# A change to a kernel

A Trainium2 kernel in Tile. Each change is traced through the code before it is run; then its result is given, and at the end why.

## The inputs

From the reference program:

~~~python
kernel_name = 'mk_sandwich_d2_jaxref_r8_0720e9'
~~~

The reference program's inputs, by name, type and shape:

~~~text
L0_attn_h: float32 [2, 512, 256]
L0_attn_wq: float32 [2048, 256]
L0_attn_bq: float32 [2048]
L0_attn_wk: float32 [2048, 256]
L0_attn_bk: float32 [2048]
L0_attn_wv: float32 [2048, 256]
L0_attn_bv: float32 [2048]
L0_attn_wo: float32 [256, 2048]
L0_attn_bo: float32 [256]
L0_attn_ln_g: float32 [256]
L0_attn_ln_b: float32 [256]
L0_ffn_gate_W_packed: int32 [2048, 128]
L0_ffn_gate_scales: float32 [2048, 8]
L0_ffn_up_W_packed: int32 [2048, 128]
L0_ffn_up_scales: float32 [2048, 8]
L0_ffn_down_W_packed: int32 [256, 1024]
L0_ffn_down_scales: float32 [256, 64]
L1_attn_W_qkv: float32 [768, 256]
L1_attn_W_out: float32 [256, 256]
L1_ffn_lut: float32 [16]
L1_ffn_gate_idx: int32 [688, 256]
L1_ffn_up_idx: int32 [688, 256]
L1_ffn_down_idx: int32 [256, 688]
~~~

## The kernel

This version passes the check below.

~~~python
import math
from collections import deque
from contextlib import ExitStack
import concourse.bass as bass
import concourse.tile as tile
from concourse import mybir
from concourse._compat import with_exitstack
from concourse.masks import make_identity
F32 = mybir.dt.float32
I32 = mybir.dt.int32
F8 = mybir.dt.float8e4
U8 = mybir.dt.uint8
SIGN = 0x80808080 - (1 << 32)
REST3 = 0x1C1C1C1C
AF = mybir.ActivationFunctionType
ALU = mybir.AluOpType
P = 128
B = 2
S = 512
D = 256
NT = S // P
NK = D // P
NH = 16
HG = 2
NG = NH // HG
DK = 128
MLP = 2048
UNIT = 512
NU = MLP // UNIT
HT = 2
TU = HT * P
NUNIT = B * NT // HT
INTER = 688
NO = -(-INTER // P)
EPS = 1e-5
EPS_LIN = 1e-9
NEG = -1e30
WARM = 12
EARLY = 2
REST = INTER - (NO - 1) * P
@with_exitstack
def sandwich_kernel(
    ctx: ExitStack,
    tc: tile.TileContext,
    x: bass.AP,
    wq: bass.AP,
    wk: bass.AP,
    wv: bass.AP,
    wo: bass.AP,
    cols: bass.AP,
    bo: bass.AP,
    cos: bass.AP,
    sin: bass.AP,
    gate_p: bass.AP,
    gate_s: bass.AP,
    up_p: bass.AP,
    up_s: bass.AP,
    down_p: bass.AP,
    down_s: bass.AP,
    wqkv: bass.AP,
    wout: bass.AP,
    lut: bass.AP,
    gate_i: bass.AP,
    up_i: bass.AP,
    down_i: bass.AP,
    out: bass.AP,
):
    nc = tc.nc
    ctx.enter_context(tc.manual_schedule())
    const = ctx.enter_context(tc.tile_pool(name="const", bufs=1))
    acts = ctx.enter_context(tc.tile_pool(name="acts", bufs=4))
    small = ctx.enter_context(tc.tile_pool(name="small", bufs=6))
    fw = ctx.enter_context(tc.tile_pool(name="fw", bufs=1))
    w1 = ctx.enter_context(tc.tile_pool(name="w1", bufs=1))
    fh = ctx.enter_context(tc.tile_pool(name="fh", bufs=2))
    psum = ctx.enter_context(tc.tile_pool(name="psum", bufs=2, space=bass.MemoryType.PSUM))
    def bank(tag):
        return psum.tile([P, 512], F32, tag=tag, name=f"ps_{tag}")
    now = [0.0]
    chains = []
    behind = deque()
    def begin(chain, delay=0.0):
        chains.append([now[0] + delay, chain])
    def poll():
        while True:
            due = [c for c in chains if c[0] <= now[0]]
            if not due:
                return
            c = min(due, key=lambda c: c[0])
            wait = next(c[1], None)
            if wait is None:
                chains.remove(c)
            else:
                c[0] = now[0] + wait
    def catch_up():
        if behind:
            behind.popleft()()
    def finish_chains():
        while chains:
            now[0] = max(now[0], min(c[0] for c in chains))
            poll()
    def matmul(out, lhsT, rhs, start, stop, **more):
        nc.tensor.matmul(out, lhsT=lhsT, rhs=rhs, start=start, stop=stop, **more)
        now[0] += (math.prod(rhs.shape[1:]) / 0.6 + 5) / 1e3
    def transpose(out, in_):
        nc.tensor.transpose(out, in_, ident)
        now[0] += 0.11
    x0 = [const.tile([P, NT, D], F32, name=f"x0_{b}") for b in range(B)]
    for t in range(NT):
        nc.sync.dma_start(out=x0[0][:, t, :], in_=x[0][t * P : (t + 1) * P, :])
    cols_sb = const.tile([P, 3 * NH + 2 * NK], F32, name="cols_sb")
    nc.scalar.dma_start(out=cols_sb, in_=cols)
    cos_sb = const.tile([P, S], F32, name="cos_sb")
    sin_sb = const.tile([P, S], F32, name="sin_sb")
    bo_sb = const.tile([P, D], F32, name="bo_sb")
    lut_sb = const.tile([P, 16], F32, name="lut_sb")
    def col(kind, i):
        at = {"q": 0, "k": NH, "v": 2 * NH, "g": 3 * NH, "b": 3 * NH + NK}[kind] + i
        return cols_sb[:, at : at + 1]
    differ = const.tile([P, 8], I32, name="differ")
    mhalf = const.tile([P, NT], F32, name="mhalf")
    nc.gpsimd.memset(mhalf, -0.5)
    ident = const.tile([P, P], F32, name="ident")
    make_identity(nc, ident)
    mask = const.tile([P, S], F32, name="mask")
    def half(t, u):
        return t[:, HT * (u % 2) : HT * (u % 2) + HT, :]
    xs = [half(x0[u // 2], u) for u in range(NUNIT)]
    def stats(y, eps):
        st = small.tile([P, 6], F32, tag="st", name="st")
        mv = small.tile([P, 2], F32, tag="mv", name="mv")
        nc.vector.bn_stats(st, y)
        nc.vector.bn_aggr(mv, st)
        ve = small.tile([P, 1], F32, tag="ve", name="ve")
        nc.gpsimd.tensor_scalar(ve, mv[:, 1:2], eps, None, ALU.add)
        rstd = small.tile([P, 1], F32, tag="rstd", name="rstd")
        nc.gpsimd.tensor_tensor(rstd, ve, mhalf[:, :1], ALU.pow)
        shift = small.tile([P, 1], F32, tag="shift", name="shift")
        nc.gpsimd.tensor_scalar(shift, mv[:, 0:1], rstd, -1.0, ALU.mult, ALU.mult)
        return rstd, shift
    def add_scaled(x, y, rstd):
        nc.vector.scalar_tensor_tensor(x, y, rstd, x, ALU.mult, ALU.add)
    def norms(u, y, stage, to, eps=EPS, strided=False):
        x = [xs[u][:, j, :] for j in range(HT)]
        first = [stats(t, eps) for t in y]
        yield 4.0 if terms else 1.7
        second = []
        for j in range(HT):
            add_scaled(x[j], y[j], first[j][0])
            second.append(stats(x[j], EPS))
        yield 5.0 if terms else 2.4
        n = acts.tile([P, HT, D], F32, tag="ln", name=f"ln{stage}_{u}")
        for j in range(HT):
            rstd, shift = second[j]
            nc.scalar.activation(n[:, j, :], x[j], AF.Identity, bias=shift, scale=rstd)
        yield 2.0 if terms else 1.3
        pt = bank("t")
        for kc in range(NK):
            for j in range(HT):
                part = n[:, j, kc::NK] if strided else n[:, j, kc * P : (kc + 1) * P]
                transpose(pt[:, kc * TU + j * P : kc * TU + (j + 1) * P], part)
        nc.scalar.copy(to.rearrange("p k t -> p (k t)"), pt)
        for j in range(HT):
            nc.scalar.activation(x[j], x[j], AF.Identity, bias=first[j][1])
        yield 0.6
    FULL = NO - 1
    wg = w1.tile([P, NK, FULL * P + 64 + REST], F32, name="wg")
    wu = w1.tile([P, NK, FULL * P], F32, name="wu")
    wd = w1.tile([P, NO, D], F32, name="wd")
    terms = deque()
    def look_up_in(scratch, pieces):
        n = [to.shape[-1] for _, to in pieces]
        ix = [scratch[:, 3 + j % 2, : n[j]].bitcast(I32) for j in range(len(pieces))]
        def fetch(j):
            if j < len(pieces):
                nc.sync.dma_start(out=ix[j], in_=pieces[j][0])
        fetch(0)
        def term(j, i):
            if i == 2:
                fetch(j + 1)
            to = pieces[j][1]
            e = to if i == 0 else scratch[:, i % 3, : n[j]]
            nc.vector.tensor_scalar(
                e, ix[j], float(i), lut_sb[:, i : i + 1], ALU.is_equal, ALU.mult
            )
            if i:
                nc.gpsimd.tensor_add(to, to, e)
        terms.extend(lambda j=j, i=i: term(j, i) for j in range(len(pieces)) for i in range(16))
    def select_in(scratch, pieces):
        n = [to.shape[-1] for _, to in pieces]
        ix = [scratch[:, j % 2, : n[j]].bitcast(I32) for j in range(len(pieces))]
        words = lut_sb.bitcast(I32)
        def fetch(j):
            if j < len(pieces):
                nc.sync.dma_start(out=ix[j], in_=pieces[j][0])
        def piece(j):
            to = pieces[j][1].bitcast(I32)
            m0, m1, m2, *s = (scratch[:, 2 + i, : n[j]].bitcast(I32) for i in range(6))
            m3 = ix[j]
            def mask(m, bit):
                return lambda: nc.vector.tensor_scalar(m, ix[j], 1 << bit, None, ALU.bitwise_and)
            def pair(t, i):
                return lambda: nc.vector.tensor_scalar(
                    t,
                    m0,
                    differ[:, i : i + 1],
                    words[:, 2 * i : 2 * i + 1],
                    ALU.bitwise_and,
                    ALU.bitwise_xor,
                )
            def pick(t, m, other):
                return lambda: nc.vector.copy_predicated(t, m, other)
            def first():
                fetch(j + 1)
                nc.vector.tensor_scalar(
                    m0, ix[j], 31, 31, ALU.logical_shift_left, ALU.arith_shift_right
                )
            return [
                first, mask(m1, 1), pair(to, 0), pair(s[0], 1), pick(to, m1, s[0]),
                mask(m2, 2), pair(s[0], 2), pair(s[1], 3), pick(s[0], m1, s[1]), pick(to, m2, s[0]),
                mask(m3, 3), pair(s[0], 4), pair(s[1], 5), pick(s[0], m1, s[1]),
                pair(s[1], 6), pair(s[2], 7), pick(s[1], m1, s[2]), pick(s[0], m2, s[1]),
                pick(to, m3, s[0]),
            ]
        fetch(0)
        for j in range(len(pieces)):
            terms.extend(piece(j))
    def look_up(n):
        for _ in range(min(n, len(terms))):
            terms.popleft()()
    wg_u, wu_u, wd_u = [], [], []
    xT1 = [None] * NUNIT
    with ExitStack() as at:
        wp = at.enter_context(tc.tile_pool(name="wp", bufs=2))
        vp = at.enter_context(tc.tile_pool(name="vp", bufs=2))
        qk = at.enter_context(tc.tile_pool(name="qk", bufs=2))
        pr = at.enter_context(tc.tile_pool(name="pr", bufs=2))
        ac = at.enter_context(tc.tile_pool(name="ac", bufs=1))
        dq = at.enter_context(tc.tile_pool(name="dq", bufs=1))
        wts = {}
        def load(name, gg):
            if gg >= B * NG:
                return
            src = {"q": wq, "k": wk, "v": wv, "o": wo}[name]
            shape = [P, HG, D] if name == "o" else [P, NK, HG * DK]
            wts[name, gg] = wp.tile(shape, F32, tag=f"w{name}", name=f"w{name}_{gg}")
            nc.sync.dma_start(out=wts[name, gg], in_=src[gg % NG])
        load("q", 0)
        load("k", 0)
        nc.sync.dma_start(out=cos_sb, in_=cos)
        nc.sync.dma_start(out=sin_sb, in_=sin)
        load("v", 0)
        load("v", 1)
        nc.sync.dma_start(out=lut_sb, in_=lut.to_broadcast([P, 16]))
        load("q", 1)
        load("k", 1)
        load("o", 0)
        nc.sync.dma_start(out=bo_sb, in_=bo.to_broadcast([P, D]))
        nc.sync.dma_start(out=x0[1], in_=x[1].rearrange("(t p) d -> p t d", p=P))
        warm = bank("o")
        def warm_up(n):
            for _ in range(n):
                nc.tensor.matmul(warm[:, :P], lhsT=ident, rhs=ident, start=True, stop=True)
        warm_up(WARM)
        xTv = [ac.tile([P, NK, S], F32, name=f"xTv_{b}") for b in range(B)]
        xT0 = [ac.tile([P, NK, S], F32, name=f"xT0_{b}") for b in range(B)]
        acc = ac.tile([P, NT, D], F32, name="h")
        turned = ac.tile([P, 4, 13, 32], F32, name="turned")
        nc.gpsimd.memset(turned, 0.0)
        holder = [None]
        def first_norms(b, wait):
            n = [
                acts.tile([P, HT, D], F32, tag="ln", name=f"n0_{b}_{j}") for j in range(NT // HT)
            ]
            st = small.tile([P, NT, 6], F32, tag="st0", name="st0", bufs=2)
            mv = small.tile([P, NT, 2], F32, tag="mv0", name="mv0", bufs=2)
            ve = small.tile([P, 2, NT], F32, tag="ve0", name="ve0", bufs=2)
            rstd = small.tile([P, 2, NT], F32, tag="rstd0", name="rstd0", bufs=2)
            shift = small.tile([P, 2, NT], F32, tag="shift0", name="shift0", bufs=2)
            def factors(k, ts, scale, more):
                nc.vector.tensor_scalar(
                    ve[:, k, ts], mv[:, ts, 1], scale, more, ALU.mult, ALU.add
                )
                nc.gpsimd.tensor_tensor(rstd[:, k, ts], ve[:, k, ts], mhalf[:, ts], ALU.pow)
            def shifted(k, ts):
                nc.vector.scalar_tensor_tensor(
                    shift[:, k, ts], mv[:, ts, 0], -1.0, rstd[:, k, ts], ALU.mult, ALU.mult
                )
            def norm(k, t, to):
                nc.scalar.activation(
                    to,
                    x0[b][:, t, :],
                    AF.Identity,
                    bias=shift[:, k, t : t + 1],
                    scale=rstd[:, k, t : t + 1],
                )
            def finished(t):
                shifted(0, slice(t, t + 1))
                norm(0, t, n[t // HT][:, t % HT, :])
            def turn(pt, kc, t):
                transpose(
                    pt[:, t * P : (t + 1) * P], n[t // HT][:, t % HT, kc * P : (kc + 1) * P]
                )
            for t in range(NT):
                nc.vector.bn_stats(st[:, t, :], x0[b][:, t, :])
                nc.vector.bn_aggr(mv[:, t, :], st[:, t, :])
                factors(0, slice(t, t + 1), 1.0 + EPS, EPS * EPS)
                if t:
                    finished(t - 1)
                if wait:
                    yield wait
            pts = []
            if wait:
                finished(NT - 1)
                yield 2 * wait
            else:
                t = NT - 1
                nc.vector.tensor_scalar(
                    n[t // HT][:, t % HT, :],
                    x0[b][:, t, :],
                    mv[:, t, 0:1],
                    rstd[:, 0, t : t + 1],
                    ALU.subtract,
                    ALU.mult,
                )
                pts = [bank("t") for _ in range(NK)]
                for t in range(NT):
                    for kc in range(NK):
                        turn(pts[kc], kc, t)
                    if t + 1 < NT:
                        warm_up(2)
            for kc in range(NK):
                if wait:
                    pt = bank("t")
                    for t in range(NT):
                        turn(pt, kc, t)
                else:
                    pt = pts[kc]
                if wait or kc == 0:
                    nc.scalar.activation(
                        xT0[b][:, kc, :], pt, AF.Identity, bias=col("b", kc), scale=col("g", kc)
                    )
                else:
                    nc.vector.tensor_scalar(
                        xT0[b][:, kc, :], pt, col("g", kc), col("b", kc), ALU.mult, ALU.add
                    )
                if wait:
                    yield wait
            for kc in range(NK):
                (nc.scalar.copy if kc or wait else nc.gpsimd.tensor_copy)(
                    xTv[b][:, kc, :].rearrange("p (t a j) -> p t j a", t=NT, j=4),
                    xT0[b][:, kc, :].rearrange("p (t j a) -> p t j a", t=NT, j=4),
                )
            yield 30.0
            while holder[0] is not None:
                yield 4.0
            holder[0] = b
            every = slice(0, NT)
            factors(1, every, 1.0, EPS)
            yield 2.0
            shifted(1, every)
            yield 2.0
            for t in range(NT):
                norm(1, t, acc[:, t, :])
                nc.gpsimd.tensor_add(acc[:, t, :], acc[:, t, :], bo_sb)
                yield 3.0
        first = first_norms(0, 0.0)
        begin(first, next(first))
        nc.gpsimd.memset(mask, 0.0)
        nc.gpsimd.affine_select(
            out=mask,
            in_=mask,
            compare_op=ALU.is_ge,
            fill=NEG,
            base=S - P,
            pattern=[[-1, S]],
            channel_multiplier=1,
        )
        def dequantised(packed, scales, u, name, w):
            cs = slice(u * UNIT, (u + 1) * UNIT)
            pk = dq.tile([P, UNIT], I32, tag="pk", name=f"pk_{name}{u}")
            nc.sync.dma_start(out=pk, in_=packed[:, cs])
            sc = dq.tile([P, UNIT], F32, tag="sc", name=f"sc_{name}{u}")
            nc.sync.dma_start(
                out=sc, in_=scales[:, cs].unsqueeze(1).to_broadcast([8, P // 8, UNIT])
            )
            p8 = dq.tile([P, UNIT], U8, tag="p8", name="p8")
            c8 = dq.tile([P, 2, UNIT], U8, tag="c8", name="c8")
            t8 = dq.tile([P, UNIT], U8, tag="t8", name="t8")
            two, t = p8.bitcast(I32), t8.bitcast(I32)
            low, high = c8[:, 0, :].bitcast(I32), c8[:, 1, :].bitcast(I32)
            def bits():
                nc.vector.tensor_scalar(
                    t, two, 4, SIGN, ALU.logical_shift_left, ALU.bitwise_and
                )
                nc.vector.tensor_scalar(
                    low, two, 2, REST3, ALU.logical_shift_left, ALU.bitwise_and
                )
                nc.vector.tensor_tensor(low, low, t, ALU.bitwise_or)
                nc.vector.tensor_scalar(
                    high, two, 2, REST3, ALU.logical_shift_right, ALU.bitwise_and
                )
                nc.vector.scalar_tensor_tensor(
                    high, two, SIGN, high, ALU.bitwise_and, ALU.bitwise_or
                )
            def values():
                nc.vector.scalar_tensor_tensor(
                    w,
                    c8.bitcast(F8),
                    64.0,
                    sc.unsqueeze(1).to_broadcast([P, 2, UNIT]),
                    ALU.mult,
                    ALU.mult,
                )
            behind.extend([lambda: nc.scalar.copy(p8, pk), bits, values])
        jobs = deque()
        for u in range(NU):
            for src, sc, name, to in ((gate_p, gate_s, "g", wg_u), (up_p, up_s, "u", wu_u)):
                w = fw.tile([P, 2, UNIT], F32, name=f"w{name}{u}")
                jobs.append((src, sc, u, name, w))
                to.append(w)
        for u in range(NU):
            w = fw.tile([P, 2, UNIT], F32, name=f"wd{u}")
            jobs.append((down_p, down_s, u, "d", w))
            wd_u.append(w)
        scratch = fh.tile([P, 5, wg.shape[-1]], F32, tag="hT", name="scratch", bufs=1)
        pieces = [(src[:, kc, :], w[:, kc, :]) for w, src in ((wg, gate_i), (wu, up_i)) for kc in range(NK)]
        half_u = wu.shape[-1] // 2
        pieces[2:] = [
            tuple(t[:, at : at + half_u] for t in p) for p in pieces[2:] for at in (0, half_u)
        ]
        pieces += [
            tuple(t[:, o : o + 2, :].rearrange("p o d -> p (o d)") for t in (down_i, wd))
            for o in range(0, NO, 2)
        ]
        look_up_in(scratch, pieces[:EARLY])
        words = lut_sb.bitcast(I32).rearrange("p (i j) -> p i j", j=2)
        p_at = [0, 128, 384, 768]
        scale = 1.0 / math.sqrt(DK)
        NS = B * NH
        qT, kT, vs, pT, ps_p, yb = {}, {}, {}, {}, {}, {}
        sums = {}
        def project(kind, i, tag="mm"):
            b, h = divmod(i, NH)
            gg, hh = divmod(i, HG)
            w = wts[kind, gg]
            ps = bank(tag)
            for kc in range(NK):
                matmul(
                    ps, w[:, kc, hh * DK : (hh + 1) * DK], xT0[b][:, kc, :], kc == 0, kc == NK - 1
                )
            bias = col(kind, h)
            a = qk.tile([P, S], F32, tag="ra", name="ra")
            r = qk.tile([P, S], F32, tag="rr", name="rr")
            to = qk.tile([P, S], F32, tag=f"T{kind}", name=f"{kind}T")
            lo, hi = slice(0, 64), slice(64, 128)
            if (kind == "k") == (i > 1):
                nc.scalar.activation(a, ps, AF.Identity, bias=bias)
                nc.gpsimd.tensor_mul(a, a, cos_sb)
            else:
                nc.vector.scalar_tensor_tensor(a, ps, bias, cos_sb, ALU.add, ALU.mult)
            nc.vector.scalar_tensor_tensor(
                r[lo], ps[hi], bias[hi], sin_sb[hi], ALU.add, ALU.mult
            )
            nc.vector.scalar_tensor_tensor(
                r[hi], ps[lo], bias[lo], sin_sb[lo], ALU.add, ALU.mult
            )
            (nc.gpsimd if i > 1 or kind == "q" else nc.vector).tensor_add(to, a, r)
            (qT if kind == "q" else kT)[i] = to
        def values(gg, pair, tag="mm"):
            b = gg // NG
            if pair == 0:
                vs[gg] = vp.tile([P, NT, HG * DK], F32, tag="v", name=f"v_{gg}")
            ps = bank(tag)
            for j in range(2):
                t = 2 * pair + j
                for kc in range(NK):
                    matmul(
                        ps[:, j * TU : (j + 1) * TU],
                        xTv[b][:, kc, t * P : (t + 1) * P],
                        wts["v", gg][:, kc, :],
                        kc == 0,
                        kc == NK - 1,
                    )
            nc.scalar.copy(vs[gg][:, 2 * pair : 2 * pair + 2, :].rearrange("p t d -> p (t d)"), ps)
        def scores(i, it, ps):
            p, mn = ps_p[i]
            n = (it + 1) * P
            nc.vector.tensor_tensor_reduce(
                out=p[:, p_at[it] : p_at[it] + n],
                in0=ps,
                in1=mask[:, S - n :],
                scale=-scale,
                scalar=3e38,
                op0=ALU.add,
                op1=ALU.min,
                accum_out=mn[:, it : it + 1],
            )
        def score_matmul(i, it, ps):
            n = (it + 1) * P
            matmul(ps, qT[i][:, it * P : n], kT[i][:, :n], True, True)
        def exps(i, it):
            p, mn = ps_p[i]
            pi = p[:, p_at[it] : p_at[it] + (it + 1) * P]
            nc.scalar.activation(
                pi,
                pi,
                AF.Exp,
                bias=mn[:, it : it + 1],
                scale=-1.0,
                accum_out=sums[i][:, it : it + 1],
            )
        def turned_p(i):
            p, _ = ps_p.pop(i)
            for it in reversed(range(NT)):
                n = it + 1
                nc.vector.transpose(
                    turned[:, :, 3 * it : 3 * it + n, :].rearrange("p j t b -> p t j b"),
                    p[:, p_at[it] : p_at[it] + n * P].rearrange("p (t j a) -> p t j a", t=n, j=4),
                )
            pT[i] = pr.tile([P, 4, 13, 32], F32, tag="pT", name="pT", bufs=1)
            for j in range(4):
                nc.sync.dma_start(
                    out=pT[i][:, j].rearrange("p t b -> p (t b)"),
                    in_=turned[32 * j : 32 * j + 32].rearrange("a j t b -> a j (t b)"),
                )
        oT = {}
        def attended(i):
            gg, hh = divmod(i, HG)
            po = bank("t")
            for jt in range(NT):
                matmul(
                    po[:, jt * P :],
                    vs[gg][:, jt, hh * DK : (hh + 1) * DK],
                    pT[i][:, :, 4 * jt : 10 + jt : 3, :].rearrange("p i t b -> p t i b"),
                    jt == 0,
                    jt == NT - 1,
                )
            oT[i] = vp.tile([P, S], F32, tag="oT", name="oT")
            nc.scalar.activation(oT[i], po, AF.Identity, bias=col("v", i % NH))
        def projected_out(i):
            b, h = divmod(i, NH)
            gg, hh = divmod(i, HG)
            if h == 0:
                yb[b] = [bank("o") for _ in range(NT // 2)]
            for t in range(NT):
                matmul(
                    yb[b][t // 2][:, (t % 2) * D : (t % 2 + 1) * D],
                    oT[i][:, t * P : (t + 1) * P],
                    wts["o", gg][:, hh, :],
                    h == 0 and t % 2 == 0,
                    h == NH - 1,
                    skip_group_check=True,
                )
        def attention_sums(b):
            for t2 in range(NT // 2):
                h = acc[:, 2 * t2 : 2 * t2 + 2, :].rearrange("p t d -> p (t d)")
                nc.vector.tensor_add(h, h, yb[b][t2])
        def after_attention(b):
            yield 0.5
            for u in (2 * b, 2 * b + 1):
                xT1[u] = late.get("lw", acts).tile(
                    [P, NK, TU], F32, tag="xT1", name=f"xT1_{u}", bufs=2
                )
                y = [half(acc, u)[:, j, :] for j in range(HT)]
                yield from norms(u, y, 1, xT1[u], strided=True)
            holder[0] = None
        hT1 = {}
        def ffn_hidden(u):
            if u % 2 == 0:
                hT1[u] = fh.tile([P, MLP // P, TU], F32, tag="hT", name=f"hT_{u}", bufs=1)
            else:
                hT1[u] = late["lw"].tile([P, MLP // P, TU], F32, tag="hTb", name=f"hT_{u}")
            nc_u = UNIT // P
            for c2 in range(0, MLP // P, 2):
                pg, pu = bank("mm"), bank("s")
                for ps, ws in ((pg, wg_u), (pu, wu_u)):
                    if ps is pu:
                        yield
                    for j in range(2):
                        q, r = divmod(c2 + j, nc_u)
                        for kc in range(NK):
                            matmul(
                                ps[:, j * TU : (j + 1) * TU],
                                ws[q][:, kc, r * P : (r + 1) * P],
                                xT1[u][:, kc, :],
                                kc == 0,
                                kc == NK - 1,
                            )
                ge = fh.tile([P, 2 * TU], F32, tag="ge", name="ge")
                nc.scalar.activation(ge, pg, AF.Gelu_apprx_tanh)
                nc.vector.tensor_mul(
                    hT1[u][:, c2 : c2 + 2, :].rearrange("p c t -> p (c t)"), ge, pu
                )
                yield
        def ffn_out(u):
            po = bank("o")
            for t in range(HT):
                for c in range(MLP // P):
                    jc, nib = divmod(c, 2)
                    matmul(
                        po[:, t * D : (t + 1) * D],
                        hT1[u][:, c, t * P : (t + 1) * P],
                        wd_u[jc // 2][:, nib, (jc % 2) * D : (jc % 2 + 1) * D],
                        c == 0,
                        c == MLP // P - 1,
                    )
                    if c % 4 == 3 and (t, c) != (HT - 1, MLP // P - 1):
                        yield
            begin(after_ffn(u, po))
            yield
        def after_ffn(u, po):
            xT2[u] = late["lp"].tile([P, NK, TU], F32, tag="xT2", name=f"xT2_{u}", bufs=1)
            yield from norms(u, [po[:, j * D : (j + 1) * D] for j in range(HT)], 2, xT2[u])
            yield from linear_attention(u)
        xT2, late = {}, {}
        def slot(i):
            b, h = divmod(i, NH)
            g2, odd = divmod(i, HG)
            if odd == 0:
                load("v", g2 + 2)
                load("o", g2)
            else:
                load("q", (i + 3) // 2)
                load("k", (i + 3) // 2)
            if i == 4:
                nc.vector.tensor_tensor(differ, words[:, :, 0], words[:, :, 1], ALU.bitwise_xor)
            if i == NH + 2:
                attention_sums(0)
                begin(after_attention(0))
            now_in, done = i < NS, not (jobs or behind)
            if now_in:
                ps_p[i] = (
                    pr.tile([P, 1280], F32, tag="p", name="p"),
                    small.tile([P, NT], F32, tag="mn", name="mn"),
                )
                sums[i] = small.tile([P, NT], F32, tag="sm", name="sm")
                s3 = bank("s")
                score_matmul(i, 3, s3)
                scores(i, 3, s3)
                s2 = bank("s")
                score_matmul(i, 2, s2[:, :384])
                score_matmul(i, 0, s2[:, 384:])
                scores(i, 2, s2[:, :384])
                exps(i, 3)
                scores(i, 0, s2[:, 384:])
                s1 = bank("t")
                score_matmul(i, 1, s1[:, :256])
                scores(i, 1, s1[:, :256])
                exps(i, 2)
                exps(i, 0)
                exps(i, 1)
            catch_up()
            if i < NS - 2:
                look_up(i > 0)
            else:
                assert not terms
            for kind in "qk":
                if (kind, i) == ("q", 0):
                    pass
                elif i + 1 < NS:
                    project(kind, i + 1)
                elif i <= NS:
                    next(main)
                    next(main)
                if kind == "q" and jobs and i % 2 == 0 and i >= 2:
                    dequantised(*jobs.popleft())
                if kind == ("q" if i else "k"):
                    if now_in:
                        rs = small.tile([P, NT], F32, tag="rs", name="rs")
                        nc.vector.reciprocal(rs, sums[i])
            if now_in:
                p, _ = ps_p[i]
                for it in reversed(range(NT)):
                    pi = p[:, p_at[it] : p_at[it] + (it + 1) * P]
                    nc.scalar.mul(pi, pi, rs[:, it : it + 1])
            if 2 <= i < NS + 2:
                projected_out(i - 2)
            if i == 0:
                values(0, 1, "t")
            elif i == 1:
                values(1, 1, "t")
            if 1 <= i < NS + 1:
                attended(i - 1)
            poll()
            if now_in:
                turned_p(i)
            if i < NS - HG:
                if i != 1:
                    values(i // 2 + 1, odd)
            elif i <= NS:
                next(main)
                next(main)
            poll()
            if i < NS - 2:
                look_up(done)
            catch_up()
        project("q", 0)
        project("k", 0)
        values(0, 0, "t")
        project("q", 1, "o")
        begin(first_norms(1, 6.0), 60.0)
        main = ffn_hidden(0)
        for i in range(NS + 2):
            slot(i)
        attention_sums(1)
        begin(after_attention(1))
    lw = late["lw"] = ctx.enter_context(tc.tile_pool(name="lw", bufs=1))
    lp = late["lp"] = ctx.enter_context(tc.tile_pool(name="lp", bufs=2))
    gp = ctx.enter_context(tc.tile_pool(name="gp", bufs=2))
    ones = lw.tile([P, TU], F32, name="ones")
    nc.gpsimd.memset(ones, 1.0)
    wqkv_sb = lw.tile([P, NK, 3 * D], F32, name="wqkv_sb")
    nc.sync.dma_start(out=wqkv_sb, in_=wqkv)
    wout_sb = lw.tile([P, NK, D], F32, name="wout_sb")
    nc.sync.dma_start(out=wout_sb, in_=wout)
    carry = {}
    scratch = lw.tile([P, 8, 2 * D], F32, name="scratch2")
    assert not terms
    select_in(scratch, pieces[EARLY:])
    def linear_attention(u):
        def flat(t):
            return t.rearrange("p k t -> p (k t)")
        def project(part, tag):
            ps = bank(tag)
            for ch in range(NK):
                for kc in range(NK):
                    matmul(
                        ps[:, ch * TU : (ch + 1) * TU],
                        wqkv_sb[:, kc, part * D + ch * P : part * D + (ch + 1) * P],
                        xT2[u][:, kc, :],
                        kc == 0,
                        kc == NK - 1,
                    )
            return ps
        def of(name, bufs=1):
            return lp.tile([P, NK, TU], F32, tag=name, name=f"{name}_{u}", bufs=bufs)
        k, q, v, ek, eq = of("k"), of("q"), of("v"), of("ek"), of("eq")
        for part, e, f in ((1, ek, k), (0, eq, q)):
            ps = project(part, "mm")
            nc.scalar.activation(flat(e), ps, AF.Relu, scale=-1.0)
            nc.scalar.activation(flat(f), ps, AF.Relu)
            yield 1.7
        ps = project(2, "s")
        nc.scalar.copy(flat(v), ps)
        for e, f in ((ek, k), (eq, q)):
            nc.scalar.activation(e, e, AF.Exp, scale=-1.0)
        for e, f in ((ek, k), (eq, q)):
            nc.vector.tensor_scalar(e, e, -1.0, 1.0, ALU.add, ALU.add)
            nc.gpsimd.tensor_add(f, f, e)
        yield 4.0
        ks, kvs, den, lT = of("ks", 2), of("kvs", 2), of("den"), of("lT")
        def running_sum(to, of_):
            for ch in range(NK):
                before = carry[to is kvs, u - 1][:, ch, TU - 1 :] if u % 2 else 0.0
                nc.vector.tensor_tensor_scan(
                    to[:, ch, :], ones, of_[:, ch, :], before, ALU.mult, ALU.add
                )
            carry[to is kvs, u] = to
        running_sum(ks, k)
        yield 1.7
        nc.vector.tensor_mul(den, q, ks)
        nc.vector.tensor_scalar(den, den, EPS_LIN, None, ALU.add)
        nc.vector.tensor_mul(v, k, v)
        yield 1.7
        running_sum(kvs, v)
        nc.gpsimd.tensor_mul(v, q, kvs)
        yield 1.7
        for ch in range(NK):
            nc.vector.reciprocal(den[:, ch, :], den[:, ch, :])
            nc.gpsimd.tensor_mul(lT[:, ch, :], v[:, ch, :], den[:, ch, :])
            yield 1.9
        yield 2.0
        po = bank("o")
        for t in range(HT):
            for ch in range(NK):
                matmul(
                    po[:, t * D : (t + 1) * D],
                    lT[:, ch, t * P : (t + 1) * P],
                    wout_sb[:, ch, :],
                    ch == 0,
                    ch == NK - 1,
                )
        yield 0.5
        t = gp.tile([P, NK, TU], F32, tag="xT3", name=f"xT3_{u}", bufs=4)
        yield from norms(u, [po[:, j * D : (j + 1) * D] for j in range(HT)], 3, t, 16 * EPS)
        xT3[u] = t
    xT3 = {}
    hT2 = [lw.tile([P, NO, TU], F32, name=f"hT2_{j}") for j in range(2)]
    for t in hT2:
        nc.gpsimd.memset(t[:, FULL, :], 0.0)
    def silu_hidden(u):
        hT = hT2[u % 2]
        def product(ps, at, w, cols):
            for kc in range(NK):
                matmul(
                    ps[: cols.stop - cols.start, at : at + TU],
                    w[:, kc, cols],
                    xT3[u][:, kc, :],
                    kc == 0,
                    kc == NK - 1,
                )
        for o in range(0, NO, 2):
            pg, pu = bank("mm"), bank("s")
            for j in range(2):
                at = j * TU
                if o + j < FULL:
                    product(pg, at, wg, slice((o + j) * P, (o + j + 1) * P))
                    product(pu, at, wu, slice((o + j) * P, (o + j + 1) * P))
                    if j == 0:
                        yield
                else:
                    product(pg, at, wg, slice(FULL * P, FULL * P + 64 + REST))
            si = gp.tile([P, 2 * TU], F32, tag="si", name="si")
            if o + 1 < FULL:
                nc.scalar.activation(si, pg, AF.Silu)
                nc.vector.tensor_mul(hT[:, o : o + 2, :].rearrange("p c t -> p (c t)"), si, pu)
            else:
                nc.scalar.activation(si[:, :TU], pg[:, :TU], AF.Silu)
                nc.vector.tensor_mul(hT[:, o, :], si[:, :TU], pu[:, :TU])
                nc.scalar.activation(si[:REST, TU:], pg[:REST, TU:], AF.Silu)
                nc.vector.tensor_mul(
                    hT[:REST, o + 1, :], si[:REST, TU:], pg[64 : 64 + REST, TU:]
                )
            yield
    def silu_out(u):
        for t in range(HT):
            po = bank("o")[:, :D]
            for o in range(NO):
                matmul(po, hT2[u % 2][:, o, t * P : (t + 1) * P], wd[:, o, :], o == 0, o == NO - 1)
            begin(written(u, t, po))
            yield
    def written(u, j, y):
        x = xs[u][:, j, :]
        rstd, shift = stats(y, EPS)
        yield 1.7
        add_scaled(x, y, rstd)
        nc.vector.tensor_scalar(x, x, shift, None, ALU.add)
        row = ((u % 2) * HT + j) * P
        nc.sync.dma_start(out=out[u // 2][row : row + P], in_=x)
    def run(work, steps=99, also=1):
        for n, _ in zip(range(steps), work):
            poll()
            look_up(also if n % 3 else 2)
    hidden = main
    for u in range(NUNIT):
        run(hidden)
        if u + 1 < NUNIT:
            hidden = ffn_hidden(u + 1)
            run(hidden, 2)
        run(ffn_out(u), also=2)
    hidden = None
    assert not terms
    for u in range(NUNIT):
        while u not in xT3:
            now[0] = max(now[0], min(c[0] for c in chains))
            poll()
        run(hidden or silu_hidden(u))
        hidden = silu_hidden(u + 1) if u + 1 in xT3 else None
        if hidden:
            run(hidden, 2)
        run(silu_out(u))
    finish_chains()
def _layout(i):
    import numpy as np
    i = {k: np.asarray(v) for k, v in i.items()}
    a0, f0, a1, f1 = "L0_attn_", "L0_ffn_", "L1_attn_", "L1_ffn_"
    def by_group(w):
        return w.reshape(NG, HG * DK, NK, P).transpose(0, 3, 2, 1)
    def by_head(v):
        return v.reshape(-1, P).T
    def by_parity(w):
        return w.reshape(MLP // 256, P, 2, -1).transpose(3, 0, 2, 1).reshape(-1, MLP)
    def contracted(w):
        return w.reshape(w.shape[0], -1, P).transpose(2, 1, 0)
    theta = (1.0 / 10000.0 ** (np.arange(0, DK, 2, dtype=np.float32) / np.float32(DK))).astype(np.float32)
    freqs = np.arange(S, dtype=np.float32)[None, :] * theta[:, None]
    cos = np.cos(freqs).astype(np.float32)
    sin = np.sin(freqs).astype(np.float32)
    gate_idx, up_idx, down_idx = (i[f1 + f"{n}_idx"] for n in ("gate", "up", "down"))
    full = (NO - 1) * P
    gap = np.zeros((64 - REST, D), gate_idx.dtype)
    gate_idx = np.concatenate([gate_idx, gap, up_idx[full:]])
    down_idx = np.pad(down_idx, ((0, 0), (0, NO * P - INTER)), mode="edge")
    named = {
        "x": i[a0 + "h"],
        "wq": by_group(i[a0 + "wq"]),
        "wk": by_group(i[a0 + "wk"]),
        "wv": by_group(i[a0 + "wv"]),
        "wo": i[a0 + "wo"].reshape(D, NG, HG, DK).transpose(1, 3, 2, 0),
        "cols": np.concatenate([by_head(i[a0 + n]) for n in ("bq", "bk", "bv", "ln_g", "ln_b")], axis=1),
        "bo": i[a0 + "bo"][None, :],
        "cos": np.concatenate([cos, cos]),
        "sin": np.concatenate([sin, -sin]),
        "gate_p": by_parity(i[f0 + "gate_W_packed"]),
        "gate_s": by_parity(i[f0 + "gate_scales"]),
        "up_p": by_parity(i[f0 + "up_W_packed"]),
        "up_s": by_parity(i[f0 + "up_scales"]),
        "down_p": contracted(i[f0 + "down_W_packed"]).reshape(P, -1),
        "down_s": i[f0 + "down_scales"].reshape(D, 8, 8).transpose(2, 1, 0).reshape(8, -1),
        "wqkv": contracted(i[a1 + "W_qkv"]),
        "wout": contracted(i[a1 + "W_out"]),
        "lut": i[f1 + "lut"][None, :],
        "gate_i": contracted(gate_idx),
        "up_i": contracted(up_idx[:full]),
        "down_i": contracted(down_idx),
    }
    return {k: np.ascontiguousarray(v) for k, v in named.items()}
def kernel(**inputs):
    import concourse.bacc as bacc
    from concourse.bass_utils import run_bass_kernel_spmd
    nc = bacc.Bacc("TRN2", target_bir_lowering=False, num_devices=1)
    arrays, args = {}, {}
    for name, a in _layout(inputs).items():
        arrays[f"in_{name}"] = a
        args[name] = nc.dram_tensor(
            f"in_{name}", a.shape, mybir.dt.from_np(a.dtype), kind="ExternalInput"
        ).ap()
    args["out"] = nc.dram_tensor("out_0", (B, S, D), F32, kind="ExternalOutput").ap()
    with tile.TileContext(nc) as tc:
        sandwich_kernel(tc, **args)
    r = run_bass_kernel_spmd(nc, [arrays], core_ids=[0])
    return r.results[0]["out_0"]
~~~

## The check

Each version is built for the chip and then run in the instruction-level simulator with its race detector on. The run must end, and the outputs must be finite and agree with the reference within bounds. A version can fail by a data race, a semaphore race, a deadlock, NaN or inf, wrong values, a read of memory that it has not written, or a refusal by the build. The simulator fills memory that was never written with NaN and refuses most reads of bytes that still belong to an earlier tile. Tile gives a tile its slot at its first write; tiles of one tag take their slots in the order in which the code first writes them, while other ready work may be reordered; a deadlock over slots is found when the kernel is built.

## Change 1, to the kernel above

~~~diff
--- before.py
+++ after.py
@@ -140,20 +140,22 @@
         return rstd, shift
     def add_scaled(x, y, rstd):
         nc.vector.scalar_tensor_tensor(x, y, rstd, x, ALU.mult, ALU.add)
+    def slow(t):
+        return 1.3 * t if terms else t
     def norms(u, y, stage, to, eps=EPS, strided=False):
         x = [xs[u][:, j, :] for j in range(HT)]
         first = [stats(t, eps) for t in y]
-        yield 4.0 if terms else 1.7
+        yield 4.0 if terms and late else 1.7
         second = []
         for j in range(HT):
             add_scaled(x[j], y[j], first[j][0])
             second.append(stats(x[j], EPS))
-        yield 5.0 if terms else 2.4
+        yield 5.0 if terms and late else 2.4
         n = acts.tile([P, HT, D], F32, tag="ln", name=f"ln{stage}_{u}")
         for j in range(HT):
             rstd, shift = second[j]
             nc.scalar.activation(n[:, j, :], x[j], AF.Identity, bias=shift, scale=rstd)
-        yield 2.0 if terms else 1.3
+        yield 2.0 if terms and late else 1.3
         pt = bank("t")
         for kc in range(NK):
             for j in range(HT):
@@ -682,9 +684,9 @@
                 values(1, 1, "t")
             if 1 <= i < NS + 1:
                 attended(i - 1)
-            poll()
             if now_in:
                 turned_p(i)
+            poll()
             if i < NS - HG:
                 if i != 1:
                     values(i // 2 + 1, odd)
@@ -740,7 +742,7 @@
             ps = project(part, "mm")
             nc.scalar.activation(flat(e), ps, AF.Relu, scale=-1.0)
             nc.scalar.activation(flat(f), ps, AF.Relu)
-            yield 1.7
+            yield slow(1.7)
         ps = project(2, "s")
         nc.scalar.copy(flat(v), ps)
         for e, f in ((ek, k), (eq, q)):
@@ -748,7 +750,7 @@
         for e, f in ((ek, k), (eq, q)):
             nc.vector.tensor_scalar(e, e, -1.0, 1.0, ALU.add, ALU.add)
             nc.gpsimd.tensor_add(f, f, e)
-        yield 4.0
+        yield slow(4.0)
         ks, kvs, den, lT = of("ks", 2), of("kvs", 2), of("den"), of("lT")
         def running_sum(to, of_):
             for ch in range(NK):
@@ -758,19 +760,19 @@
                 )
             carry[to is kvs, u] = to
         running_sum(ks, k)
-        yield 1.7
+        yield slow(1.7)
         nc.vector.tensor_mul(den, q, ks)
         nc.vector.tensor_scalar(den, den, EPS_LIN, None, ALU.add)
         nc.vector.tensor_mul(v, k, v)
-        yield 1.7
+        yield slow(1.7)
         running_sum(kvs, v)
         nc.gpsimd.tensor_mul(v, q, kvs)
-        yield 1.7
+        yield slow(1.7)
         for ch in range(NK):
             nc.vector.reciprocal(den[:, ch, :], den[:, ch, :])
             nc.gpsimd.tensor_mul(lT[:, ch, :], v[:, ch, :], den[:, ch, :])
-            yield 1.9
-        yield 2.0
+            yield slow(1.9)
+        yield slow(2.0)
         po = bank("o")
         for t in range(HT):
             for ch in range(NK):
@@ -781,7 +783,7 @@
                     ch == 0,
                     ch == NK - 1,
                 )
-        yield 0.5
+        yield slow(0.5)
         t = gp.tile([P, NK, TU], F32, tag="xT3", name=f"xT3_{u}", bufs=4)
         yield from norms(u, [po[:, j * D : (j + 1) * D] for j in range(HT)], 3, t, 16 * EPS)
         xT3[u] = t
@@ -833,7 +835,7 @@
     def written(u, j, y):
         x = xs[u][:, j, :]
         rstd, shift = stats(y, EPS)
-        yield 1.7
+        yield 1.7 if u + 1 == NUNIT else 3.0
         add_scaled(x, y, rstd)
         nc.vector.tensor_scalar(x, x, shift, None, ALU.add)
         row = ((u % 2) * HT + j) * P
@@ -841,7 +843,7 @@
     def run(work, steps=99, also=1):
         for n, _ in zip(range(steps), work):
             poll()
-            look_up(also if n % 3 else 2)
+            look_up(also if n % 2 else 2)
     hidden = main
     for u in range(NUNIT):
         run(hidden)
~~~

### Trace

1. The diff, hunk by hunk.
   - Hunk 1 adds `slow(t)`. The waits in `norms` become 4.0/5.0/2.0 only if `terms and late`, else 1.7/2.4/1.3.
   - Hunk 2 moves the mid-slot `poll()` behind `turned_p(i)`.
   - Hunks 3 to 6 scale the `linear_attention` waits by 1.3 while `terms` is non-empty. The chain uses PSUM tags `mm`, `s` and `o`, and `lp` tiles.
   - Hunk 7 changes the wait in `written` from 1.7 to 3.0, except for the last unit. It touches tag `o` and the `small` tags.
   - Hunk 8 changes the look-up pace from `n % 3` to `n % 2`.
   - No operand, shape or address changes.

2. Names. `late` is assigned by `xT2, late = {}, {}` before the first `slot`, and `norms` first runs from slot 18. `slow` reads `terms`, which exists by then. During attention `late` is empty, so the short waits apply.

3. Is the moved `poll()` harmful? `turned_p` adds nothing to `now`, so the same chain steps come due. A chain step writes and reads its `pt` within itself. `acc` goes to batch 1 only after `holder[0] = None`, which follows the last `norms` of batch 0. A faster chain 0 only frees it sooner.

4. Do the look-ups finish? Seven pieces of 19 give 133 terms.
   - `main` has made 14 of its 16 yields by slot 32.
   - Unit 0 does 3 + 3 + 16 = 22, units 1 and 2 do 21 + 3 + 16 = 40 each, and unit 3 does 21 + 16 = 37.
   - The sum is 139, so `assert not terms` holds. The terms run out after step 5 of `ffn_out(3)`.
   - Early look-ups are 29 plus 4 in slots 26 to 29, against 32 terms. That is unchanged.

5. Waits only move program points, so the question is slot order. Tag `o` has `bufs=2`. A `written` tile is read by `stats(y, EPS)` and, after the yield, for the last time by `add_scaled`. The `po` of `linear_attention` likewise lives until the second stage of `norms`. Can a third `o` tile be written and read before either earlier one gets its last reader?

6. Clock units. A 256-column matmul adds 0.4317, an FFN step 1.727, four transposes 0.44, and one `silu_out` tile (six matmuls) 2.59. Take 0 at the start of `for u in range(NUNIT)`.
   - `after_attention(1)` polls at 1.73, 3.45, 8.63, 13.81, 17.26 and 19.43, and its second `norms` ends at 35.84.
   - `ffn_out(0)` ends at 21.15, and chain 0 begins.
   - Chain 0 projects at 37.57, 42.75 and 47.93. Its 5.2 wait expires at 54.87, just after the poll at 54.85.
   - `ffn_out(1)` ends at 68.65. Chain 0 writes its `o` bank at 77.28, after chain 1 read `po_1` for the last time at 73.83. No third tile is live.

7. Middle trip. `ffn_out(2)` ends at 117.87. Chain 1 writes its `o` bank at 124.78, after chain 2's `add_scaled` at 123.05. `xT3[1]` is set by about 146. `xT2` and the `lp` tiles of chain 1 are read before chain 2 rewrites them. This is clean.

8. Last FFN trip. Chain 2 resumes at 153.28 and 156.74 with terms left, then at 160.19, 161.92 and 165.37 without. Chain 3 begins at 163.64 with short waits.
   - Final loop, `silu_hidden(0)`: at 170.55 chain 3 transposes and chain 2 writes its `o` bank. Chain 3's first projection follows, and `now` is 174.44.
   - At 176.17 chain 2 runs `add_scaled`, and chain 3 makes its second projection. The third is at 180.49, ending at 182.22 and due again at 186.22.

9. `silu_out(0)`. The first tile ends at 186.97. Chain 3 does `ks` (due 188.67), and `written(0, 0)` runs its stats, due 189.97. The second tile ends at 189.56. Chain 3 goes on to 191.26, and `written(0, 1)` runs its stats. The first `add_scaled` is still pending, but only two `o` tiles are live. Both are released at 191.29 and 193.01. This unit closes.

10. `silu_out(1)`. Chain 3 does `kvs` at 191.29, the first reciprocal at 193.01 and the second at 195.60, due 197.50. The two steps of `silu_hidden(2)` poll at 197.33 (not due) and at 199.06, where `yield slow(2.0)` sets 201.06.
    - The first tile, po0, ends at 201.65. `poll()` takes chain 3 first: `po = bank("o")`, four matmuls, `now` 203.37, due 203.87. Then `written(1, 0)` runs its stats and, with 3.0, is due at 206.37.
    - Both `o` slots are now held: po0 awaits its `add_scaled`, and chain 3's `po` has had no reader yet.
    - The second tile, po1, is issued on TensorE and needs a slot. `now` becomes 205.96.
    - The poll runs chain 3 (203.87): first stats of `norms`, next stage at 207.66. It then runs `written(1, 1)` (205.96): `bn_stats` of po1. `written(1, 0)` at 206.37 is not due.

11. Does that close a cycle? po1's matmul waits for a slot. po0's slot is freed by `add_scaled`, which stands later on the VectorE queue than `bn_stats(po1)`. Chain 3's slot also needs an `add_scaled` later on that queue. `bn_stats(po1)` waits for po1's matmuls. The Trainium skill's PSUM page says ScalarE/VectorE/GpSimdE queues are strict FIFO, so the later reader cannot pass, and `tc.manual_schedule()` keeps the written order. The cycle closes.

12. Was it open before? With 1.7, `written(1, 0)` would be due at 205.07, ahead of `written(1, 1)` at 205.96. `min` on the due time would emit its `add_scaled` before `bn_stats(po1)`, so po0's slot frees. The new 3.0 exceeds the 2.59 of one output tile, and that reverses the order.

13. How sensitive is the meeting? Had the wait at 197.50 been met at 197.33, the next due time would be 199.33. That misses 199.06, so the bank would still be taken at the 201.65 poll. The meeting does not hang on that small margin.

14. Weighing. Values, bounds and look-up counts close. The one fault is the three-way hold on tag `o` in `silu_out(1)`, fixed by the emitted order rather than by run timing. The forecast is a slot deadlock found at build. The remaining doubt is the hand-kept clock and how strictly the manual schedule holds the order.

Verdict before the run: it deadlocks (chance of passing: 10 in 100).

### Result

The version deadlocked.

~~~text
DeadlockException: Deadlock detected!
Tile ps_o_4606 (needed by I-4607, InstMatmult from kernel.py::103) is waiting for a slot of tag 'o' of pool 'psum' (bufs=2); all of that tag's slots are held by ps_o_4584, ps_o_4591.
If the tiles on a line above must be live at the same time, raise bufs= for their tag or give some of them another tag.
  line 922, in kernel: with tile.TileContext(nc) as tc:
~~~

## Trying a fix

Steps 10 to 12 found it: ps_o_4584 is po0, ps_o_4591 chain 3's `po`, and ps_o_4606 po1, whose first matmul is I-4607. The first tile's wait must stay below the 2.59 of one output tile; 2.4 does, and remains longer than 1.7.

~~~diff
--- before.py
+++ after.py
@@ -836,5 +836,5 @@
         x = xs[u][:, j, :]
         rstd, shift = stats(y, EPS)
-        yield 1.7 if u + 1 == NUNIT else 3.0
+        yield 1.7 if u + 1 == NUNIT else 2.4
         add_scaled(x, y, rstd)
         nc.vector.tensor_scalar(x, x, shift, None, ALU.add)
~~~

`written(1, 0)` falls due at 205.77, before `written(1, 1)` at 205.96, so `add_scaled` of po0 precedes `bn_stats(po1)` on VectorE and the slot frees. In `silu_out(0)` and `silu_out(2)` the same order holds. `written(1, 1)` still finishes well before the next `o` tile, and six buffers suffice for the `small` tags. The remaining risk is a hidden fault in an earlier hunk. Chance of passing: 90 in 100.

The patched version passed the check.

The run confirms that the build now orders the instructions, and the outputs agree; the patched version was not run on a chip. The patch cures the fault for the check and keeps every other hunk, none of which was tested alone. It gives up the 3.0 for both tiles of a unit; by the hand clock, shortening the wait for `j == 0` alone would have been narrower. The order still rests on that clock.

## Why change 1 failed

A PSUM slot must get its last reader ahead of the first reader of the tile that waits for it, when both stand on one in-order engine whose written order `tc.manual_schedule()` keeps and no other slot of the tag can come free. The slot count is in the code and the message; the queue rule is on the skill's PSUM page. Before the change, 1.7 against the 2.59 of one output tile kept that order; nothing in the code enforces it.

On a chip. The build stops while the instructions are being ordered, so no program exists and nothing reaches a chip.

The trace in hindsight. The forecast was right, and by the true cause. Steps 10 to 12 decided it: `linear_attention` takes an `o` bank between the two output tiles, and 3.0 exceeds the 2.59 of one tile. Step 11 took it on trust that `tc.manual_schedule()` keeps the written order; the result bears this out. Step 6 is wrong in its times for chain 0, without effect on its conclusion: the transposes of `after_attention(1)` carry `now` past chain 0's due time of about 33.5, so the same `poll()` also runs chain 0's transposes. Its projections then end at 37.57, 42.75 and 47.93, its 5.2 wait expires at 53.13, just after the poll at 53.11, and the write of its `o` bank starts at 75.56, still after 73.83. The message does not name the unit, so unit 1 is likely and rests on the hand clock. The doubt in step 14 about that clock is settled as far as the order of the three tiles, and the pass of the patched version, whose only new number is the 2.4, agrees with it.

To carry over. When a change lengthens a wait before the last read of a PSUM tile in a hand-clocked schedule, compare the new due time with the time at which the tile that must take its slot gets its first reader on the same in-order engine. Count tiles that other chains take from the tag in between.
